# Moving the RMS-norm sum of squares from ScalarE to VectorE, re-spacing the norm steps in the plan, and thinning the semaphores of the mixer units

A Trainium2 kernel in raw Bass, reviewed for correctness before it was run.

## The reference

~~~python
import numpy as np
import jax
import jax.numpy as jnp
def _softmax(x, axis=-1):
    return jax.nn.softmax(x, axis=axis)
def _gelu(x):
    return jax.nn.gelu(x, approximate=True)
def _silu(x):
    return jax.nn.silu(x)
def _sigmoid(x):
    return jax.nn.sigmoid(x)
def _layernorm(x, axis=-1, eps=1e-05):
    m = jnp.mean(x, axis=axis, keepdims=True)
    v = jnp.var(x, axis=axis, keepdims=True)
    return (x - m) / jnp.sqrt(v + eps)
def _scatter_add(tgt, idx, src, axis=0):
    return tgt.at[idx].add(src)
def _segment_sum(src, seg, n):
    return jax.ops.segment_sum(src, seg, n)
kernel_name = 'mk_seq_preln_d1_jaxref_r4_5f5f25'
def setup_inputs(seed: int=0):
    np.random.seed(seed)
    _w = jnp.asarray
    def _L0_attn_setup():
        import jax, jax.numpy as jnp
        import numpy as np
        from jax import lax
        D_MODEL = 512
        D_INNER = 1024
        D_CONV = 4
        B, T = (4, 512)
        def _rmsnorm(h):
            n = jnp.sqrt(jnp.sum(h * h, axis=-1, keepdims=True))
            return h / jnp.maximum(n, 1e-12) * h.shape[-1] ** 0.5
        def _mamba_fallback(h, W_in, conv_w, conv_b, W_out):
            xz = jnp.einsum('btd,ed->bte', h, W_in)
            xp, z = jnp.split(xz, 2, axis=-1)
            xc = lax.conv_general_dilated(xp.transpose(0, 2, 1), conv_w, window_strides=(1,), padding=[(D_CONV - 1, 0)], dimension_numbers=('NCH', 'OIH', 'NCH'), feature_group_count=D_INNER) + conv_b[None, :, None]
            xc = xc.transpose(0, 2, 1)
            y = jax.nn.silu(xc) * jax.nn.silu(z)
            return jnp.einsum('bte,de->btd', y, W_out)
        key = jax.random.key(seed)
        ks = jax.random.split(key, 7)
        std = 0.02
        return {'x': jax.random.normal(ks[0], (B, T, D_MODEL), jnp.float32), 'W_in': jax.random.normal(ks[1], (2 * D_INNER, D_MODEL), jnp.float32) * std, 'conv_w': jax.random.normal(ks[2], (D_INNER, 1, D_CONV), jnp.float32) * std, 'conv_b': jnp.zeros((D_INNER,), jnp.float32), 'W_out': jax.random.normal(ks[3], (D_MODEL, D_INNER), jnp.float32) * std, 'W_mlp1': jax.random.normal(ks[4], (4 * D_MODEL, D_MODEL), jnp.float32) * std, 'W_mlp2': jax.random.normal(ks[5], (D_MODEL, 4 * D_MODEL), jnp.float32) * std}
    _L0_attn_in = _L0_attn_setup()
    def _L0_ffn_setup():
        import jax, jax.numpy as jnp
        import numpy as np
        E = 16
        D = 512
        H = 352
        HS = 2 * 352
        TOP_K = 6
        ROUTE_SCALE = 1.0
        key = jax.random.key(seed)
        ks = jax.random.split(key, 16)
        s = 0.02
        return {'x': jax.random.normal(ks[0], (4, 256, D), dtype=jnp.float32), 'gate_w': jax.random.normal(ks[1], (E, D), dtype=jnp.float32) * s, 'gate_b': jax.random.normal(ks[2], (E,), dtype=jnp.float32) * s, 'w1': jax.random.normal(ks[3], (E, H, D), dtype=jnp.float32) * s, 'b1': jax.random.normal(ks[4], (E, H), dtype=jnp.float32) * s, 'w2': jax.random.normal(ks[5], (E, D, H), dtype=jnp.float32) * s, 'b2': jax.random.normal(ks[6], (E, D), dtype=jnp.float32) * s, 'w3': jax.random.normal(ks[7], (E, H, D), dtype=jnp.float32) * s, 'b3': jax.random.normal(ks[8], (E, H), dtype=jnp.float32) * s, 'ws1': jax.random.normal(ks[9], (HS, D), dtype=jnp.float32) * s, 'bs1': jax.random.normal(ks[10], (HS,), dtype=jnp.float32) * s, 'ws2': jax.random.normal(ks[11], (D, HS), dtype=jnp.float32) * s, 'bs2': jax.random.normal(ks[12], (D,), dtype=jnp.float32) * s, 'ws3': jax.random.normal(ks[13], (HS, D), dtype=jnp.float32) * s, 'bs3': jax.random.normal(ks[14], (HS,), dtype=jnp.float32) * s}
    _L0_ffn_in = _L0_ffn_setup()
    _d = {'L0_attn_x': _L0_attn_in['x'], 'L0_attn_W_in': _L0_attn_in['W_in'], 'L0_attn_conv_w': _L0_attn_in['conv_w'], 'L0_attn_conv_b': _L0_attn_in['conv_b'], 'L0_attn_W_out': _L0_attn_in['W_out'], 'L0_attn_W_mlp1': _L0_attn_in['W_mlp1'], 'L0_attn_W_mlp2': _L0_attn_in['W_mlp2'], 'L0_ffn_gate_w': _L0_ffn_in['gate_w'], 'L0_ffn_gate_b': _L0_ffn_in['gate_b'], 'L0_ffn_w1': _L0_ffn_in['w1'], 'L0_ffn_b1': _L0_ffn_in['b1'], 'L0_ffn_w2': _L0_ffn_in['w2'], 'L0_ffn_b2': _L0_ffn_in['b2'], 'L0_ffn_w3': _L0_ffn_in['w3'], 'L0_ffn_b3': _L0_ffn_in['b3'], 'L0_ffn_ws1': _L0_ffn_in['ws1'], 'L0_ffn_bs1': _L0_ffn_in['bs1'], 'L0_ffn_ws2': _L0_ffn_in['ws2'], 'L0_ffn_bs2': _L0_ffn_in['bs2'], 'L0_ffn_ws3': _L0_ffn_in['ws3'], 'L0_ffn_bs3': _L0_ffn_in['bs3']}
    _x0 = _d['L0_attn_x']
    _d['L0_attn_x'] = jax.random.normal(jax.random.fold_in(jax.random.key(seed), 1), (4, 512, 512), dtype=_x0.dtype)
    del _x0
    return _d
def reference(L0_attn_x, L0_attn_W_in, L0_attn_conv_w, L0_attn_conv_b, L0_attn_W_out, L0_attn_W_mlp1, L0_attn_W_mlp2, L0_ffn_gate_w, L0_ffn_gate_b, L0_ffn_w1, L0_ffn_b1, L0_ffn_w2, L0_ffn_b2, L0_ffn_w3, L0_ffn_b3, L0_ffn_ws1, L0_ffn_bs1, L0_ffn_ws2, L0_ffn_bs2, L0_ffn_ws3, L0_ffn_bs3):
    def _L0_attn_ref(x, W_in, conv_w, conv_b, W_out, W_mlp1, W_mlp2):
        import jax, jax.numpy as jnp
        import numpy as np
        from jax import lax
        D_MODEL = 512
        D_INNER = 1024
        D_CONV = 4
        B, T = (4, 512)
        def _rmsnorm(h):
            n = jnp.sqrt(jnp.sum(h * h, axis=-1, keepdims=True))
            return h / jnp.maximum(n, 1e-12) * h.shape[-1] ** 0.5
        def _mamba_fallback(h, W_in, conv_w, conv_b, W_out):
            xz = jnp.einsum('btd,ed->bte', h, W_in)
            xp, z = jnp.split(xz, 2, axis=-1)
            xc = lax.conv_general_dilated(xp.transpose(0, 2, 1), conv_w, window_strides=(1,), padding=[(D_CONV - 1, 0)], dimension_numbers=('NCH', 'OIH', 'NCH'), feature_group_count=D_INNER) + conv_b[None, :, None]
            xc = xc.transpose(0, 2, 1)
            y = jax.nn.silu(xc) * jax.nn.silu(z)
            return jnp.einsum('bte,de->btd', y, W_out)
        h = _rmsnorm(x)
        x = x + _mamba_fallback(h, W_in, conv_w, conv_b, W_out)
        h = _rmsnorm(x)
        m = jnp.einsum('bte,de->btd', jax.nn.relu(jnp.einsum('btd,ed->bte', h, W_mlp1)), W_mlp2)
        return x + m
    def _L0_ffn_ref(x, gate_w, gate_b, w1, b1, w2, b2, w3, b3, ws1, bs1, ws2, bs2, ws3, bs3):
        import jax, jax.numpy as jnp
        import numpy as np
        E = 16
        D = 512
        H = 352
        HS = 2 * 352
        TOP_K = 6
        ROUTE_SCALE = 1.0
        shape = x.shape
        xf = x.reshape(-1, shape[-1])
        scores = xf @ gate_w.T
        probs = jax.nn.softmax(scores.astype(jnp.float32), axis=-1)
        biased = probs + gate_b
        _, idx = jax.lax.top_k(biased, TOP_K)
        weights = jnp.take_along_axis(probs, idx, axis=1) * ROUTE_SCALE
        weights = weights.astype(x.dtype)
        onehot = jax.nn.one_hot(idx, E, dtype=weights.dtype)
        cw = jnp.einsum('tk,tke->te', weights, onehot)
        def expert_step(y, params):
            W1, B1, W2, B2, W3, B3, c = params
            h = jax.nn.silu(xf @ W1.T + B1) * (xf @ W3.T + B3)
            out = h @ W2.T + B2
            return (y + c[:, None] * out, None)
        y0 = jnp.zeros_like(xf)
        y, _ = jax.lax.scan(expert_step, y0, (w1, b1, w2, b2, w3, b3, cw.T))
        z = jax.nn.silu(xf @ ws1.T + bs1) * (xf @ ws3.T + bs3) @ ws2.T + bs2
        return (y + z).reshape(shape)
    x = L0_attn_x
    x = x + _L0_attn_ref(_layernorm(x, axis=-1), L0_attn_W_in, L0_attn_conv_w, L0_attn_conv_b, L0_attn_W_out, L0_attn_W_mlp1, L0_attn_W_mlp2)
    x = x + _L0_ffn_ref(_layernorm(x, axis=-1), L0_ffn_gate_w, L0_ffn_gate_b, L0_ffn_w1, L0_ffn_b1, L0_ffn_w2, L0_ffn_b2, L0_ffn_w3, L0_ffn_b3, L0_ffn_ws1, L0_ffn_bs1, L0_ffn_ws2, L0_ffn_bs2, L0_ffn_ws3, L0_ffn_bs3)
    return x
_drawn_inputs = setup_inputs
def setup_inputs(seed=0):
    import zlib
    import numpy as np
    out = dict(_drawn_inputs(seed))
    spreads = {'L0_attn_conv_b': (0.0, 0.8)}
    factors = {'L0_attn_W_in': 8.0,
     'L0_attn_conv_w': 8.0,
     'L0_attn_W_out': 8.0,
     'L0_ffn_gate_w': 8.0,
     'L0_ffn_gate_b': 8.0,
     'L0_ffn_w1': 8.0,
     'L0_ffn_b1': 25.444,
     'L0_ffn_w2': 8.0,
     'L0_ffn_b2': 196.486,
     'L0_ffn_w3': 8.0,
     'L0_ffn_b3': 26.255,
     'L0_ffn_bs1': 64.0,
     'L0_ffn_bs2': 146.506,
     'L0_ffn_bs3': 64.0,
     'L0_ffn_ws1': 8.0,
     'L0_ffn_ws2': 8.0,
     'L0_ffn_ws3': 8.0}
    for name, (base, spread) in spreads.items():
        noise = np.random.default_rng([zlib.crc32(name.encode()), seed]).standard_normal(out[name].shape)
        drawn = base * np.exp(spread * noise) if base else spread * noise
        out[name] = jnp.asarray(drawn.astype(out[name].dtype))
    for name, factor in factors.items():
        out[name] = (out[name] * factor).astype(out[name].dtype)
    return out
~~~

## The kernel before

This version passed the check below.

Parts that the change does not touch are left out, as marked.

~~~python
from contextlib import ExitStack
import concourse.bass as bass
from concourse import mybir
F32 = mybir.dt.float32
F16 = mybir.dt.float16
I32 = mybir.dt.int32
U32 = mybir.dt.uint32
ALU = mybir.AluOpType
ACT = mybir.ActivationFunctionType
AX = mybir.AxisListType
P = 128
D = 512
KD = D // P
T = 2048
NB = 4
TB = T // NB
NT = TB // P
TAPS = 4
E = 16
TOP = 6
HE = 352
SHARED = 2
NTS = 3
SLOT = NTS * P
MAX_SLOTS = -(-T // SLOT)
N_SLOTS = (TOP * T + E * (SLOT - 1)) // SLOT
PER = 3
SHARED_UNITS = (3, 3)
WS = 64.0
EPS = 1e-5
FLOOR = -3.0e38
TAKEN = -3.3e38
MIX, MLP, SHARED = range(3)
UP = 2 * KD * P
COLS = {MIX: UP + D, MLP: UP + 2 * D, SHARED: UP + D}
WCOLS = 4 * COLS[MLP]
XG = WCOLS - KD * SLOT
PASSES = ((0, 0), (0, 1), (1, 0))
HSLOTS = 3
ROWBUFS = 8
FIRST_SLOTS = [min(N_SLOTS, (TOP * T + (E - TOP + k + 1) * (SLOT - 1)) // SLOT) for k in range(TOP)]
EARLY_FROM = FIRST_SLOTS[0] + 1
EARLY_ADDS = 2
def plan():
    per = {(MIX, 0): 4, (MIX, 1): 4, (MLP, 0): 4, (MLP, 1): 4, (SHARED, 0): SHARED_UNITS[0],
           (SHARED, 1): SHARED_UNITS[1]}
    units = [(ph, g, b, c, c == n - 1) for (ph, g), n in per.items() for b in range(NB) for c in range(n)]
    at = {u[:4]: n for n, u in enumerate(units)}
    ahead = at[SHARED, 1, 0, 0]
    before, after = ({n: [] for n in range(ahead + 2)} for _ in range(2))
    before[0] += [("T", 0, 0, 0), ("T", 0, 0, 1), ("split", 1)]
    after[0] += [("split", 2), ("stats", 1)]
    after[1] += [("split", 3), ("center", 1)]
    after[2].append(("scale", 0, 1))
    before[3].append(("T", 0, 1, 0))
    after[3].append(("T", 0, 1, 1))
    for b in range(2, NB):
        u = at[MIX, 0, b, 0]
        after[u - 6].append(("stats", b))
        after[u - 5].append(("center", b))
        after[u - 4].append(("scale", 0, b))
        before[u - 2].append(("T", 0, b, 0))
        before[u - 1].append(("T", 0, b, 1))
    for b in range(NB):
        last = at[MIX, 1, b, 3]
        after[last + 2].append(("scale", 1, b))
        before[last + 4].append(("T", 1, b, 0))
        before[last + 5].append(("T", 1, b, 1))
        after[at[MLP, 0, b, 1]].append(("X", b))
        last = at[MLP, 1, b, 3]
        after[last + 2].append(("final", b))
        for n, step in enumerate((("T", 2, b, 0), ("T", 2, b, 1), ("G", b), ("P", b))):
            before[last + 3 + n].append(step)
    for group in range(3):
# ... lines 75 to 78 left out
    after[ahead - 3].append(("rows",))
    first = 16 + SHARED_UNITS[0]
    for n, u in enumerate((ahead - 4, ahead - 3, ahead - 2, ahead, ahead + 1, ahead + 1)):
        after[u].append(("split", first + n))
    def down(n):
        return [("D", n), ("evac", n)] if units[n][4] else [("D", n)]
    steps = [("stats", 0), ("center", 0), ("scale", 0, 0), ("split", 0)]
    for n in range(ahead):
        steps += (down(n - 2) if n >= 2 else []) + before[n] + [("U", n)] + after[n]
    steps += [("RT", 0, 0)] + down(ahead - 2) + [("RT", 0, 1), ("RU", 0)] + after[ahead]
    steps += down(ahead - 1) + [("RU", 1)] + after[ahead + 1]
    r = PER * (N_SLOTS - 1)
    tail = [("RD", r), ("RU", r + 2), "adds", ("RD", r + 1), ("U", ahead), "adds", ("RD", r + 2),
# ... lines 92 to 101 left out
def layer(nc, x, w_mix, w_mlp, w_shared, w_moe, conv, gate_w, gate_b, out_bias, out):
# ... lines 103 to 105 left out
    N_ITEMS = len(items)
    SLOT_ITEMS = 2 + PER
    N_LOOP = N_SLOTS - 1
    tail_items = [s for s in tail if s[0] in ("U", "RU")]
    item_of.update({s: N_ITEMS + SLOT_ITEMS * N_LOOP + n for n, s in enumerate(tail_items)})
    N_SPLITS = 16 + SHARED_UNITS[0]
    R_UNITS = PER * N_SLOTS
    run_of, run = {}, 0
    for n, unit in enumerate(units):
        run_of[n] = run
        run += unit[4]
        if n + 1 == N_AHEAD:
            N_RUNS = run
            run += N_SLOTS
    assert N_LOOP % 2 == 0 and 2 * PER % HSLOTS == 0 and max(SHARED_UNITS) <= PER
    def seq(u):
        return u if u < N_AHEAD else u + R_UNITS
    def gated(u):
        return u if units[u][0] == MIX else seq(u) - 32
    R0 = N_AHEAD - 32
    f_rows = nc.dram_tensor("f_rows", [T, D], F32, kind="Internal").ap()
    y_rows = nc.dram_tensor("y_rows", [N_SLOTS * SLOT, D], F32, kind="Internal").ap()
    token_at = nc.dram_tensor("token_at", [E * T, 1], I32, kind="Internal").ap()
    slot_dram = nc.dram_tensor("slot_dram", [P, 2], I32, kind="Internal").ap()
    with ExitStack() as ctx:
        def sb(name, shape, dt=F32):
            return ctx.enter_context(nc.sbuf_tensor(name, shape, dt))
        def sem(name):
            return ctx.enter_context(nc.semaphore(name))
# ... lines 135 to 144 left out
        h32 = sb("h32", [P, TB])
        xpad = sb("xpad", [P, 2, TAPS - 1 + TB + 1])
        ident = sb("ident", [P, P])
        convp = sb("convp", [P, 8, TAPS + 1])
        stats = sb("stats", [P, NT, 6])
        mv = sb("mv", [P, NT, 2])
        small = sb("small", [P, 8, NT])
        gate32 = sb("gate32", [P, KD, E])
        gate16 = sb("gate16", [P, 2, KD, E], F16)
        gbias = sb("gbias", [P, E])
        score = sb("score", [P, NT, E])
        prob = sb("prob", [P, NT, E])
        biased = sb("biased", [P, NT, E + 2])
# ... lines 158 to 191 left out
        ring = ctx.enter_context(nc.psum_tensor("ring", [P, 4, TB], F32))
        downs = ctx.enter_context(nc.psum_tensor("downs", [P, NT, D], F32))
# ... lines 194 to 207 left out
        now_ready = sem("now_ready")
        filled = sem("filled")
        tile_done = sem("tile_done")
        w_high = sem("w_high")
        sqrt_done = sem("sqrt_done")
        exp_done = sem("exp_done")
        act_step = sem("act_step")
        x_used = sem("x_used")
        final_ready = sem("final_ready")
        gate_high = sem("gate_high")
        t_high = sem("t_high")
        xp_ready = sem("xp_ready")
        silu_ready = sem("silu_ready")
# ... lines 221 to 231 left out
        gate_ready = sem("gate_ready")
        cw_ready = sem("cw_ready")
        conv_ready = sem("conv_ready")
        places_ready = sem("places_ready")
        slots_ready = sem("slots_ready")
        got_used = sem("got_used")
        h32_ready = sem("h32_ready")
        h_ready = sem("h_ready")
        acc_added = sem("acc_added")
        dve_step = sem("dve_step")
        def got(n):
            c0 = PER * COLS[SHARED] + n % 2 * 2 * D
            return weights[:, n % ROWBUFS // 4, n // 2 % 2, c0:c0 + 2 * D].bitcast(F32)
# ... lines 245 to 269 left out
        def tiles(n):
            routed = min(max(n - N_AHEAD, 0), R_UNITS)
            return NT * (n - routed) + NTS * routed
        def sums(run):
            routed = min(max(run - N_RUNS, 0), N_SLOTS)
            return NT * (run - routed) + NTS * routed
        def t_item(n, b, h):
            return item_of[("T", n, b, h)]
        def unit_weights(u):
# ... lines 279 to 282 left out
        def _(sp):
            def load_x(b):
                sp.dma_start(xin, x[b * TB:(b + 1) * TB, :].rearrange("(t p) d -> p t d", p=P)).then_inc(x_loaded, 16)
            def load_w(w, source):
                if w >= 2:
# ... lines 288 to 290 left out
            for dst, src in ((convp[:], conv), (gate32[:], gate_w), (gbias[:], gate_b.partition_broadcast(P)),
                             (ob[:], out_bias)):
                sp.dma_start(dst, src).then_inc(const_loaded, 16)
            x_after = {3: 1, 4: 2, 6: 3, 8: 4, 14: 5, 15: 6, 16: 7}
            def store_f(b):
# ... lines 296 to 298 left out
            for w in range(N_SPLITS):
                load_w(w, w_mix[w] if w < 8 else w_mlp[w - 8] if w < 16 else w_shared[w - 16])
                if w in x_after:
                    n = x_after[w]
                    if n <= NB:
                        sp.wait_ge(x_used, n)
                    else:
                        sp.wait_ge(x_added, n - NB)
# ... lines 307 to 323 left out
            def store_slot(s):
                sp.wait_ge(acc_added, s * NTS + (NT * N_RUNS + NTS))
                dst = y_rows.rearrange("(q p) d -> p q d", p=P)[:, bass.ds(s * NTS, NTS), :]
                sp.dma_start(dst, yout[:]).then_inc(stored, 16)
# ... lines 328 to 340 left out
            for b in range(NB):
                for t in range(NT):
                    sp.wait_ge(acc_added, sums(N_RUNS + N_SLOTS + b) + t + 1)
                    sp.wait_ge(got_used, (TOP - 1) * NB * NT + b * NT + t + 1)
                    r = b * TB + t * P
                    sp.dma_start(out[r:r + P, :], acc[:, b, t, :]).then_inc(out_stored, 16)
            sp.wait_ge(out_stored, 16 * NB * NT)
        @block.gpsimd
        def _(pool):
# ... lines 350 to 368 left out
            for b in range(NB):
                pool.wait_ge(places_ready, b + 1)
                for t in range(NT):
                    for k in range(TOP):
                        pool.indirect_dma_start(
                            token_at, bass.IndirectOffsetOnAxis(ap=table_i[:, b, t, k:k + 1].bitcast(U32), axis=0),
                            token_no[:, b * NT + t:b * NT + t + 1], None).then_inc(table_set, 16)
            pool.wait_ge(table_set, 16 * (1 + NB * NT * TOP))
            pool.dma_start(tokens[:, 0:E * T // P], token_at.rearrange("(p q) a -> p (q a)", p=P)).then_inc(tokens_loaded, 16)
# ... lines 378 to 417 left out
        def _(pe):
# ... lines 419 to 439 left out
            def slot_for(item):
                if item >= 2:
                    pe.wait_ge(freed, item - 1)
                return item % 2
            def transpose_rows(slot, source, h, n_tiles=NT):
                for k in range(2):
                    for t in range(n_tiles):
                        d0 = (2 * h + k) * P
                        tr = pe.transpose(ring[:, 2 * slot + k, t * P:(t + 1) * P], source[:, t, d0:d0 + P], ident[:])
                    tr.then_inc(filled, 1)
            def up_unit(step):
                u = step[1]
                ph, g, b, c, _ = units[u]
                s = slot_for(item_of[step])
                if g == 0 and c == 0:
                    pe.wait_ge(freed, t_item(ph, b, 1) + 1)
                if b == 0:
                    if ph != SHARED:
# ... lines 458 to 465 left out
            def down_unit(u):
                ph, g, b, c, last = units[u]
                if ph == MLP:
                    pe.wait_ge(freed, item_of[("U", u)] + 1)
                else:
                    pe.wait_ge(h_ready, gated(u) + 1)
                biased = last and (ph, g) == (SHARED, 0)
                if biased:
                    pe.wait_ge(freed, item_of[("P", b)] + 1)
                down(seq(u) % HSLOTS, 1 + (ph == MLP), *unit_weights(u), c == 0, last,
                     sums_read(run_of[u]) if run_of[u] else None, bias_of=b if biased else None)
            def transpose_slot(t, l, h):
                item = t * (2 * SLOT_ITEMS) + (N_ITEMS + SLOT_ITEMS * l + h)
                pe.wait_ge(freed, item - 1)
                par = (l + 1) % 2
                pe.wait_ge(rows_loaded[par], t * (16 * NTS) + 16 * NTS * ((l + 1) // 2 + 1))
                transpose_rows((N_ITEMS + SLOT_ITEMS * l + h) % 2, rows[:, par], h, NTS)
            def up_slot(t, item, n):
                pe.wait_ge(freed, t * (2 * SLOT_ITEMS) + (item - 1))
                pe.wait_ge(w_ready, t * (2 * PER) + (N_SPLITS + n + 1))
                buf = (n // PER + 1) % 2
                up(item % 2, buf, n % PER * COLS[SHARED],
                   lambda px, k: weights[:, buf, px, XG + k * SLOT:XG + (k + 1) * SLOT], SLOT)
            def down_slot(t, n):
                pe.wait_ge(h_ready, t * (2 * PER) + (R0 + n + 1))
                c = n % PER
                down((N_AHEAD + n) % HSLOTS, 1, (n // PER + 1) % 2, c * COLS[SHARED], c == 0, c == PER - 1,
                     [t * (2 * NTS) + (NT * N_RUNS + NTS * (n // PER - 1) + k + 1) for k in range(NTS)], NTS)
            def walk(order):
                for step in order:
# ... lines 496 to 508 left out
                    elif kind == "G":
                        b = step[1]
                        s = slot_for(item_of[step])
                        pe.wait_ge(freed, t_item(2, b, 1) + 1)
                        pe.wait_ge(gate_ready, 1)
                        for t in range(NT):
# ... lines 515 to 519 left out
                            if t % 2:
                                mm.then_inc(filled, 1)
                    elif kind == "P":
                        s = slot_for(item_of[step])
# ... lines 524 to 529 left out
                        pe.matmul(ring[:, 2 * s, NT * E:(NT + 1) * E], ones16[:], prior16[:, NT, :],
                                  start=True, stop=True).then_inc(filled, 1)
                        pe.wait_ge(cw_ready, step[1] + 1)
                        for t in range(NT):
                            tr = pe.transpose(ring[0:E, 2 * s + 1, t * P:(t + 1) * P], cw[:, t, :], ident[:])
                        tr.then_inc(filled, 1)
                    elif kind == "RT":
                        s = slot_for(item_of[step])
                        pe.wait_ge(rows_loaded[0], 16 * NTS)
                        transpose_rows(s, rows[:, 0], step[2], NTS)
                    elif kind == "RU":
                        if step[1] == 0:
                            pe.wait_ge(freed, item_of[("RT", 0, 1)] + 1)
                        up_slot(0 if step[1] < 2 else N_LOOP // 2,
                                item_of[step] if step[1] < 2 else N_ITEMS, step[1] % (2 * PER))
# ... lines 545 to 562 left out
        def _(act):
            roots = 0
            exps = 0
            centers = 0
            def root():
                nonlocal roots
                roots += 1
                act.wait_ge(sqrt_in, roots)
                act.activation(small[:, 1, :], small[:, 0, :], ACT.Sqrt).then_inc(sqrt_done, 1)
            act_steps = 0
            def link(ins):
                nonlocal act_steps
                act_steps += 1
                ins.then_inc(act_step, 1)
                act.wait_ge(act_step, act_steps)
            def centered(src, dst):
                nonlocal centers
                centers += 1
                act.wait_ge(center_ready, centers)
                for t in range(NT):
                    ins = act.activation(dst[:, t, :], src[:, t, :], ACT.Identity, scale=small[:, 2, t:t + 1],
                                         bias=small[:, 3, t:t + 1])
                return ins
            def norms(n, b):
                if n or b:
                    before = (n, b - 1) if b else (n - 1, NB - 1)
                    act.wait_ge(filled, 2 * t_item(*before, 1) + 2)
                for t in range(NT):
                    ins = act.activation(nat[:, t, :], acc[:, b, t, :], ACT.Square, accum_out=small[:, 4, t:t + 1])
                link(ins)
                act.activation(small[:, 5, :], small[:, 4, :], ACT.Sqrt).then_inc(sqrt_done, 1)
            def split_high(stage, loads, free_at, buf, base, cols):
                act.wait_ge(w_loaded[stage], loads)
                if free_at is not None:
                    act.wait_ge(tile_done, free_at)
                act.activation(weights[:, buf, 0, base:base + cols], staged[:, stage, 0:cols], ACT.Copy,
                               scale=WS).then_inc(w_high, 1)
            def gated_unit(fill, slot, silu_slot, bias, read, hslot, done, n_tok=TB):
                act.wait_ge(filled, fill)
                act.activation(sil[:, silu_slot, 0:n_tok], ring[:, 2 * slot, 0:n_tok], ACT.Silu, scale=1 / WS,
                               bias=bias).then_inc(silu_ready, 1)
                act.wait_ge(freed, read)
                act.wait_ge(tile_done, done)
                act.activation(hidden[:, hslot, 0, 0, 0:n_tok], tmp[:, silu_slot, 0:n_tok], ACT.Copy,
                               scale=1 / WS).then_inc(h_high, 1)
            def transposed_slot(t, l, h):
                c0 = N_ITEMS + SLOT_ITEMS * l + h
                act.wait_ge(filled, t * (4 * SLOT_ITEMS) + (2 * c0 + 2))
                x0 = XG + 2 * h * SLOT
                act.activation(weights[:, l % 2, 0, x0:x0 + 2 * SLOT].rearrange("p (k t) -> p k t", k=2),
# ... lines 613 to 623 left out
            def copy_slot(t, l):
                act.wait_ge(stored, t * 32 + 16 * (NB + l))
                for k in range(NTS):
                    act.wait_ge(tile_done, t * (2 * PER * NTS) + (tiles(N_AHEAD + PER * l + 2) + k + 1))
                    act.activation(yout[:, k, :], downs[:, k, :], ACT.Copy, scale=1 / WS).then_inc(acc_added, 1)
            def walk(order):
                nonlocal exps
                for step in order:
                    kind = step[0]
                    if kind == "split":
                        w = step[1]
                        buf, j, cols = split_place(w)
                        split_high(w % 2, 16 * (w // 2 + 1), split_after(w) or None, buf, j * cols, cols)
                    elif kind == "stats":
                        root()
                    elif kind == "center":
                        link(centered(xin, acc[:, step[1]]))
                        norms(0, step[1])
                        act.sem_inc(x_used, 1)
                    elif kind == "final":
                        b = step[1]
                        if b:
                            act.wait_ge(filled, 2 * t_item(2, b - 1, 1) + 2)
                            act.wait_ge(stored, 16 * b)
                        centered(acc[:, b], nat).then_inc(final_ready, 1)
                    elif kind == "T":
                        _, n, b, h = step
                        s = item_of[step] % 2
                        act.wait_ge(filled, 2 * item_of[step] + 2)
                        act.activation(xt[:, b, 0, 2 * h:2 * h + 2, :], ring[:, 2 * s:2 * s + 2, :],
                                       ACT.Copy).then_inc(t_high, 1)
                    elif kind == "U":
                        u = step[1]
                        ph, g, b, c, _ = units[u]
                        item = item_of[step]
                        s = item % 2
                        if ph == MIX:
                            act.wait_ge(filled, 2 * item + 1)
                            if u >= 2:
                                act.wait_ge(conv_ready, u - 1)
                            act.activation(xpad[:, u % 2, TAPS - 1:TAPS - 1 + TB], ring[:, 2 * s, :], ACT.Copy,
                                           scale=1 / WS).then_inc(xp_ready, 1)
                            if u >= 2:
                                act.wait_ge(h32_ready, u - 1)
                            cc = 4 * g + c
                            act.activation(tmp[:, u % 2, :], ring[:, 2 * s, :], ACT.Identity,
                                           scale=convp[:, cc, TAPS - 1:TAPS], bias=convp[:, cc, TAPS:TAPS + 1])
                            act.wait_ge(filled, 2 * item + 2)
                            act.activation(sil[:, u % 2, :], ring[:, 2 * s + 1, :], ACT.Silu,
                                           scale=1 / WS).then_inc(silu_ready, 1)
                            act.wait_ge(conv_ready, u + 1)
                            act.activation(tmp[:, u % 2, :], tmp[:, u % 2, :], ACT.Silu).then_inc(conv_silu, 1)
                            act.wait_ge(h32_ready, u + 1)
                            if u >= HSLOTS:
                                act.wait_ge(tile_done, tiles(u - HSLOTS + 1))
                            act.activation(hidden[:, u % HSLOTS, 0, 0, :], h32[:], ACT.Copy).then_inc(h_high, 1)
                        elif ph == MLP:
                            act.wait_ge(filled, 2 * item + 2)
                            act.wait_ge(tile_done, tiles(u - HSLOTS + 1))
                            act.activation(hidden[:, u % HSLOTS, 0, :, :], ring[:, 2 * s:2 * s + 2, :],
                                           ACT.Relu).then_inc(h_high, 1)
                        else:
                            gated_unit(2 * item + 1, s, gated(u) % 2, ebias[:, 0, c, 0:1], item + 1,
                                       seq(u) % HSLOTS, tiles(seq(u) - HSLOTS + 1))
                    elif kind == "evac" and units[step[1]][:2] == (MIX, 1):
                        act.wait_ge(acc_added, sums(run_of[step[1]] + 1))
                        norms(1, units[step[1]][2])
                    elif kind == "evac" and units[step[1]][:2] == (MLP, 1):
                        root()
                    elif kind == "G":
                        exps += 1
                        act.wait_ge(exp_in, exps)
                        act.activation(prob[:], score[:], ACT.Exp).then_inc(exp_done, 1)
# ... lines 697 to 705 left out
            def transposed_first(item, h):
                act.wait_ge(filled, 2 * item + 2)
                x0 = XG + 2 * h * SLOT
                act.activation(weights[:, 1, 0, x0:x0 + 2 * SLOT].rearrange("p (k t) -> p k t", k=2),
                               ring[:, 2 * (item % 2):2 * (item % 2) + 2, 0:SLOT], ACT.Copy).then_inc(t_high, 1)
            act.wait_ge(const_loaded, 64)
            act.activation(gate16[:, 0], gate32[:], ACT.Copy, scale=WS).then_inc(gate_high, 1)
            act.wait_ge(const_scaled, 1)
            walk(steps)
# ... lines 715 to 728 left out
        def _(dve):
            steps_done = 0
            roots = 0
            def link(ins):
                nonlocal steps_done
                steps_done += 1
                ins.then_inc(dve_step, 1)
                dve.wait_ge(dve_step, steps_done)
            def root():
                nonlocal roots
                roots += 1
                dve.wait_ge(sqrt_done, roots)
            def split_low(stage, buf, base, cols, high, bias):
                dve.wait_ge(w_high, high)
                if bias is not None:
                    dve.tensor_copy(bias[:, 0:1], staged[:, stage, cols:cols + 1])
                    dve.tensor_scalar(bias[:, 1:2], staged[:, stage, cols + 1:cols + 2], WS, None, ALU.mult)
                dve.scalar_tensor_tensor(out=weights[:, buf, 1, base:base + cols], in0=staged[:, stage, 0:cols],
                                         scalar=WS, in1=weights[:, buf, 0, base:base + cols], op0=ALU.mult,
                                         op1=ALU.subtract).then_inc(w_ready, 1)
            def statistics(src):
                for t in range(NT):
                    ins = dve.bn_stats(stats[:, t, :], src[:, t, :])
# ... lines 752 to 754 left out
                link(ins)
                dve.tensor_scalar(small[:, 0, :], mv[:, :, 1], EPS, None, ALU.add).then_inc(sqrt_in, 1)
            def center():
                root()
                link(dve.reciprocal(small[:, 2, :], small[:, 1, :]))
                dve.scalar_tensor_tensor(out=small[:, 3, :], in0=mv[:, :, 0], scalar=-1.0, in1=small[:, 2, :],
                                         op0=ALU.mult, op1=ALU.mult).then_inc(center_ready, 1)
            def scale_rows(src):
                root()
                link(dve.tensor_scalar(small[:, 6, :], small[:, 5, :], 1e-12, None, ALU.max))
                link(dve.reciprocal(small[:, 7, :], small[:, 6, :]))
                for t in range(NT):
                    ins = dve.tensor_scalar(nat[:, t, :], src[:, t, :], small[:, 7, t:t + 1], float(D) ** 0.5,
                                            ALU.mult, ALU.mult)
                ins.then_inc(nat_ready, 1)
            def mixer_unit(u, item):
                cc = 4 * units[u][1] + units[u][3]
                dve.wait_ge(xp_ready, u + 1)
                dve.wait_ge(silu_ready, u + 1)
                for tap in range(TAPS - 1):
                    ins = dve.scalar_tensor_tensor(out=tmp[:, u % 2, :], in0=xpad[:, u % 2, tap:tap + TB],
                                                   scalar=convp[:, cc, tap:tap + 1], in1=tmp[:, u % 2, :],
                                                   op0=ALU.mult, op1=ALU.add)
                    if tap == 0:
                        ins.then_inc(freed, 1)
                        dve.wait_ge(freed, item + 1)
                    elif tap < TAPS - 2:
                        link(ins)
                ins.then_inc(conv_ready, 1)
                dve.wait_ge(conv_silu, u + 1)
                dve.tensor_tensor(h32[:], tmp[:, u % 2, :], sil[:, u % 2, :], ALU.mult).then_inc(h32_ready, 1)
                dve.wait_ge(h_high, u + 1)
                dve.tensor_tensor(hidden[:, u % HSLOTS, 1, 0, :], h32[:], hidden[:, u % HSLOTS, 0, 0, :],
                                  ALU.subtract).then_inc(h_ready, 1)
            def gated_unit(fill, slot, silu_at, silu_slot, bias, hslot, high, n_tok=TB):
                dve.wait_ge(filled, fill)
                dve.wait_ge(silu_ready, silu_at)
                dve.scalar_tensor_tensor(out=tmp[:, silu_slot, 0:n_tok], in0=ring[:, 2 * slot + 1, 0:n_tok],
                                         scalar=bias, in1=sil[:, silu_slot, 0:n_tok], op0=ALU.add, op1=ALU.mult).then_inc(freed, 1)
                dve.wait_ge(h_high, high)
                dve.scalar_tensor_tensor(out=hidden[:, hslot, 1, 0, 0:n_tok], in0=tmp[:, silu_slot, 0:n_tok],
                                         scalar=1 / WS, in1=hidden[:, hslot, 0, 0, 0:n_tok], op0=ALU.mult,
                                         op1=ALU.subtract).then_inc(h_ready, 1)
            def gate(b, item):
                s = item % 2
                dve.wait_ge(filled, 2 * item + 2)
                dve.tensor_scalar(score[:].rearrange("p (a t) e -> p a (t e)", a=2),
                                  ring[:, 2 * s:2 * s + 2, 0:2 * E], 1 / WS, None, ALU.mult).then_inc(freed, 1)
                dve.wait_ge(freed, item + 1)
                link(dve.tensor_reduce(small[:, 0, :], score[:], AX.X, ALU.max))
                dve.tensor_tensor(score[:], score[:], small[:, 0, :].unsqueeze(2).to_broadcast([P, NT, E]),
# ... lines 806 to 820 left out
                link(dve.tensor_tensor(mask[:], marked[:, :, 0:E], biased[:, :, 0:E], ALU.not_equal))
                dve.tensor_tensor(cw[:], mask[:], prob[:], ALU.mult).then_inc(cw_ready, 1)
                if b:
                    dve.wait_ge(filled, 2 * item_of[("P", b - 1)] + 2)
                    link(dve.tensor_copy(prior16[:, 0, :], prior16[:, NT, :]))
                dve.tensor_copy(mask16[:], mask[:])
                for t in range(NT):
                    ins = dve.tensor_tensor(prior16[:, t + 1, :], prior16[:, t, :], mask[:, t, :], ALU.add)
                    if t + 1 < NT:
                        link(ins)
                ins.then_inc(mask_ready, 1)
            def running_sum(src, bufs):
                step = 1
                for n in range(4):
# ... lines 835 to 839 left out
            def places(b, item):
                s = item % 2
                link(dve.memset(cwt(b), 1.0))
                dve.wait_ge(filled, 2 * item + 2)
                if b == NB - 1:
                    dve.tensor_copy(count[:], ring[:, 2 * s, NT * E:(NT + 1) * E])
                dve.tensor_copy(cwt(b)[0:E, :], ring[0:E, 2 * s + 1, :])
                dve.tensor_tensor(place[:], ring[:, 2 * s, 0:NT * E].rearrange("p (t e) -> p t e", t=NT),
                                  first_place[:].unsqueeze(1).to_broadcast([P, NT, E]), ALU.add).then_inc(freed, 1)
                dve.wait_ge(freed, item + 1)
                upto_here = running_sum(mask[:], (rank[:, 0], rank[:, 1]))
                dve.wait_ge(cw_ready, b + 1)
                link(dve.tensor_tensor(rank[:, 0], upto_here, mask[:], ALU.mult))
                def picked(src, dst):
                    for k in range(TOP):
                        link(dve.scalar_tensor_tensor(out=pick[:, k % 2], in0=rank[:, 0], scalar=float(k + 1),
# ... lines 856 to 862 left out
                dve.scalar_tensor_tensor(out=table_i[:, b], in0=low_i[:], scalar=float(E * T // P), in1=high_i[:],
                                         op0=ALU.mult, op1=ALU.add).then_inc(places_ready, 1)
                picked(cw, weight_k)
                if b == NB - 1:
                    slot_table()
            def slot_table():
# ... lines 869 to 887 left out
                dve.tensor_copy(slot_i[:, 0:1], slot_f[:, 3:4])
                dve.tensor_scalar(slot_i[:, 1:2], slot_f[:, 0:1], float(PER), None, ALU.mult).then_inc(slots_ready, 1)
            def out_rows():
                eq = h32[:, 0:NT * TOP * E].rearrange("p (n e) -> p n e", e=E)
# ... lines 892 to 901 left out
            def transposed_low(item, s, high, buf, h):
                dve.wait_ge(t_high, high)
                x0 = XG + 2 * h * SLOT
                parts = [weights[:, buf, p, x0:x0 + 2 * SLOT].rearrange("p (k t) -> p k t", k=2) for p in range(2)]
                dve.tensor_tensor(parts[1], ring[:, 2 * s:2 * s + 2, 0:SLOT], parts[0], ALU.subtract).then_inc(freed, 1)
            def unit_slot(t, item, n):
                gated_unit(t * (4 * SLOT_ITEMS) + (2 * item + 2), item % 2, t * (2 * PER) + (R0 + n + 1), (R0 + n) % 2,
                           ebias[:, (n // PER + 1) % 2, n % PER, 1:2], (N_AHEAD + n) % HSLOTS,
                           t * (2 * PER) + (N_AHEAD + n + 1), SLOT)
            def split_slot(t, n):
                w = N_SPLITS + n
                buf = (n // PER + 1) % 2
                split_low(w % 2, buf, n % PER * COLS[SHARED], COLS[SHARED], t * (2 * PER) + (w + 1),
                          ebias[:, buf, n % PER])
            adds = 0
            def add_output(n):
# ... lines 918 to 922 left out
                dve.scalar_tensor_tensor(out=acc[:, b, t, :], in0=got(n), scalar=weight_k[:, b, t, k:k + 1],
                                         in1=acc[:, b, t, :], op0=ALU.mult, op1=ALU.add).then_inc(got_used, 1)
                adds = n + 1
            def walk(order):
                for step in order:
# ... lines 928 to 931 left out
                        split_low(w % 2, buf, j * cols, cols, w + 1, ebias[:, buf, j] if w >= 16 else None)
                    elif kind == "stats":
                        dve.wait_ge(x_loaded, 16 * (step[1] + 1))
                        statistics(xin)
                    elif kind in ("center", "final"):
                        center()
                    elif kind == "scale":
                        scale_rows(acc[:, step[2]])
                    elif kind == "X":
                        b = step[1]
                        dve.wait_ge(x_loaded, 16 * (NB + b + 1))
                        dve.tensor_tensor(acc[:, b], acc[:, b], xin, ALU.add).then_inc(x_added, 1)
                        dve.wait_ge(x_added, b + 1)
                    elif kind == "T":
# ... lines 946 to 948 left out
                        dve.tensor_tensor(xt[:, b, 1, 2 * h:2 * h + 2, :], ring[:, 2 * s:2 * s + 2, :],
                                          xt[:, b, 0, 2 * h:2 * h + 2, :], ALU.subtract).then_inc(freed, 1)
                    elif kind == "U":
                        u = step[1]
# ... lines 953 to 957 left out
                        elif ph == MLP:
                            dve.wait_ge(h_high, u + 1)
                            dve.scalar_tensor_tensor(out=hidden[:, u % HSLOTS, 1, :, :],
                                                     in0=ring[:, 2 * s:2 * s + 2, :], scalar=0.0,
                                                     in1=hidden[:, u % HSLOTS, 0, :, :], op0=ALU.max,
                                                     op1=ALU.subtract).then_inc(freed, 1)
                        else:
                            gated_unit(2 * item + 2, s, gated(u) + 1, gated(u) % 2, ebias[:, 0, c, 1:2],
                                       seq(u) % HSLOTS, seq(u) + 1)
                    elif kind == "evac":
                        u = step[1]
                        ph, g, b, c, _ = units[u]
                        scale = 1 / WS ** 2 if ph == MLP else 1 / WS
                        if adds:
                            dve.wait_ge(got_used, adds)
                        for t in range(NT):
                            dve.wait_ge(tile_done, tiles(seq(u)) + t + 1)
                            dve.scalar_tensor_tensor(out=acc[:, b, t, :], in0=downs[:, t, :], scalar=scale,
                                                     in1=acc[:, b, t, :], op0=ALU.mult, op1=ALU.add
                                                     ).then_inc(acc_added, 1)
                        dve.wait_ge(acc_added, sums(run_of[u] + 1))
                        if (ph, g) == (MLP, 1):
                            statistics(acc[:, b])
# ... lines 981 to 1050 left out
def kernel(**inputs):
# ... lines 1052 to 1056 left out
    args = [nc.dram_tensor(n, v.shape, F32, kind="ExternalInput").ap() for n, v in arrays.items()]
    args.append(nc.dram_tensor("out", (T, D), F32, kind="ExternalOutput").ap())
# ... lines 1059 to 1062 left out
~~~

## The change

The sum of squares behind each RMS norm moves from ScalarE `Square` activations to a VectorE `tensor_tensor_reduce`, as a step of its own called "squares". Its root goes through the same `sqrt_in`/`sqrt_done` exchange and the same columns of `small` as the layer-norm root. The plan spreads stats, center, squares and scale over more units so that neither engine stalls in one long step. In the mixer units, `freed` moves to the final product and takes over from `h32_ready`, while `xp_ready` and `conv_silu` cover what `silu_ready` covered, so counts of `silu_ready` drop by `N_MIX`.

~~~diff
--- before.py
+++ after.py
@@ -47,26 +47,29 @@
     units = [(ph, g, b, c, c == n - 1) for (ph, g), n in per.items() for b in range(NB) for c in range(n)]
     at = {u[:4]: n for n, u in enumerate(units)}
     ahead = at[SHARED, 1, 0, 0]
     before, after = ({n: [] for n in range(ahead + 2)} for _ in range(2))
-    before[0] += [("T", 0, 0, 0), ("T", 0, 0, 1), ("split", 1)]
-    after[0] += [("split", 2), ("stats", 1)]
-    after[1] += [("split", 3), ("center", 1)]
-    after[2].append(("scale", 0, 1))
+    before[0] += [("T", 0, 0, 0), ("T", 0, 0, 1), ("split", 1), ("stats", 1)]
+    after[0] += [("split", 2), ("center", 1)]
+    after[1] += [("split", 3), ("squares", 0, 1)]
+    after[2] += [("scale", 0, 1), ("stats", 2)]
     before[3].append(("T", 0, 1, 0))
-    after[3].append(("T", 0, 1, 1))
+    after[3] += [("T", 0, 1, 1), ("center", 2), ("squares", 0, 2)]
+    after[4].append(("scale", 0, 2))
+    after[5].append(("stats", 3))
+    after[6].append(("center", 3))
+    after[7].append(("squares", 0, 3))
+    after[8].append(("scale", 0, 3))
     for b in range(2, NB):
         u = at[MIX, 0, b, 0]
-        after[u - 6].append(("stats", b))
-        after[u - 5].append(("center", b))
-        after[u - 4].append(("scale", 0, b))
         before[u - 2].append(("T", 0, b, 0))
         before[u - 1].append(("T", 0, b, 1))
     for b in range(NB):
         last = at[MIX, 1, b, 3]
-        after[last + 2].append(("scale", 1, b))
-        before[last + 4].append(("T", 1, b, 0))
-        before[last + 5].append(("T", 1, b, 1))
+        after[last + 2].append(("squares", 1, b))
+        after[last + 3].append(("scale", 1, b))
+        before[last + 5].append(("T", 1, b, 0))
+        before[last + 6].append(("T", 1, b, 1))
         after[at[MLP, 0, b, 1]].append(("X", b))
         last = at[MLP, 1, b, 3]
         after[last + 2].append(("final", b))
         for n, step in enumerate((("T", 2, b, 0), ("T", 2, b, 1), ("G", b), ("P", b))):
@@ -81,9 +84,9 @@
     for n, u in enumerate((ahead - 4, ahead - 3, ahead - 2, ahead, ahead + 1, ahead + 1)):
         after[u].append(("split", first + n))
     def down(n):
         return [("D", n), ("evac", n)] if units[n][4] else [("D", n)]
-    steps = [("stats", 0), ("center", 0), ("scale", 0, 0), ("split", 0)]
+    steps = [("stats", 0), ("center", 0), ("squares", 0, 0), ("scale", 0, 0), ("split", 0)]
     for n in range(ahead):
         steps += (down(n - 2) if n >= 2 else []) + before[n] + [("U", n)] + after[n]
     steps += [("RT", 0, 0)] + down(ahead - 2) + [("RT", 0, 1), ("RU", 0)] + after[ahead]
     steps += down(ahead - 1) + [("RU", 1)] + after[ahead + 1]
@@ -117,13 +120,14 @@
         if n + 1 == N_AHEAD:
             N_RUNS = run
             run += N_SLOTS
     assert N_LOOP % 2 == 0 and 2 * PER % HSLOTS == 0 and max(SHARED_UNITS) <= PER
+    N_MIX, N_MLP = (sum(unit[0] == kind for unit in units) for kind in (MIX, MLP))
     def seq(u):
         return u if u < N_AHEAD else u + R_UNITS
     def gated(u):
-        return u if units[u][0] == MIX else seq(u) - 32
-    R0 = N_AHEAD - 32
+        return u if units[u][0] == MIX else seq(u) - N_MLP
+    R0 = N_AHEAD - N_MLP
     f_rows = nc.dram_tensor("f_rows", [T, D], F32, kind="Internal").ap()
     y_rows = nc.dram_tensor("y_rows", [N_SLOTS * SLOT, D], F32, kind="Internal").ap()
     token_at = nc.dram_tensor("token_at", [E * T, 1], I32, kind="Internal").ap()
     slot_dram = nc.dram_tensor("slot_dram", [P, 2], I32, kind="Internal").ap()
@@ -147,9 +151,9 @@
         ident = sb("ident", [P, P])
         convp = sb("convp", [P, 8, TAPS + 1])
         stats = sb("stats", [P, NT, 6])
         mv = sb("mv", [P, NT, 2])
-        small = sb("small", [P, 8, NT])
+        small = sb("small", [P, 6, NT])
         gate32 = sb("gate32", [P, KD, E])
         gate16 = sb("gate16", [P, 2, KD, E], F16)
         gbias = sb("gbias", [P, E])
         score = sb("score", [P, NT, E])
@@ -210,9 +214,8 @@
         tile_done = sem("tile_done")
         w_high = sem("w_high")
         sqrt_done = sem("sqrt_done")
         exp_done = sem("exp_done")
-        act_step = sem("act_step")
         x_used = sem("x_used")
         final_ready = sem("final_ready")
         gate_high = sem("gate_high")
         t_high = sem("t_high")
@@ -234,9 +237,8 @@
         conv_ready = sem("conv_ready")
         places_ready = sem("places_ready")
         slots_ready = sem("slots_ready")
         got_used = sem("got_used")
-        h32_ready = sem("h32_ready")
         h_ready = sem("h_ready")
         acc_added = sem("acc_added")
         dve_step = sem("dve_step")
         def got(n):
@@ -568,30 +570,16 @@
                 nonlocal roots
                 roots += 1
                 act.wait_ge(sqrt_in, roots)
                 act.activation(small[:, 1, :], small[:, 0, :], ACT.Sqrt).then_inc(sqrt_done, 1)
-            act_steps = 0
-            def link(ins):
-                nonlocal act_steps
-                act_steps += 1
-                ins.then_inc(act_step, 1)
-                act.wait_ge(act_step, act_steps)
             def centered(src, dst):
                 nonlocal centers
                 centers += 1
                 act.wait_ge(center_ready, centers)
                 for t in range(NT):
                     ins = act.activation(dst[:, t, :], src[:, t, :], ACT.Identity, scale=small[:, 2, t:t + 1],
                                          bias=small[:, 3, t:t + 1])
                 return ins
-            def norms(n, b):
-                if n or b:
-                    before = (n, b - 1) if b else (n - 1, NB - 1)
-                    act.wait_ge(filled, 2 * t_item(*before, 1) + 2)
-                for t in range(NT):
-                    ins = act.activation(nat[:, t, :], acc[:, b, t, :], ACT.Square, accum_out=small[:, 4, t:t + 1])
-                link(ins)
-                act.activation(small[:, 5, :], small[:, 4, :], ACT.Sqrt).then_inc(sqrt_done, 1)
             def split_high(stage, loads, free_at, buf, base, cols):
                 act.wait_ge(w_loaded[stage], loads)
                 if free_at is not None:
                     act.wait_ge(tile_done, free_at)
@@ -633,14 +621,12 @@
                     if kind == "split":
                         w = step[1]
                         buf, j, cols = split_place(w)
                         split_high(w % 2, 16 * (w // 2 + 1), split_after(w) or None, buf, j * cols, cols)
-                    elif kind == "stats":
+                    elif kind in ("stats", "squares"):
                         root()
                     elif kind == "center":
-                        link(centered(xin, acc[:, step[1]]))
-                        norms(0, step[1])
-                        act.sem_inc(x_used, 1)
+                        centered(xin, acc[:, step[1]]).then_inc(x_used, 1)
                     elif kind == "final":
                         b = step[1]
                         if b:
                             act.wait_ge(filled, 2 * t_item(2, b - 1, 1) + 2)
@@ -659,22 +645,21 @@
                         s = item % 2
                         if ph == MIX:
                             act.wait_ge(filled, 2 * item + 1)
                             if u >= 2:
-                                act.wait_ge(conv_ready, u - 1)
+                                act.wait_ge(freed, item_of[("U", u - 2)] + 1)
                             act.activation(xpad[:, u % 2, TAPS - 1:TAPS - 1 + TB], ring[:, 2 * s, :], ACT.Copy,
-                                           scale=1 / WS).then_inc(xp_ready, 1)
-                            if u >= 2:
-                                act.wait_ge(h32_ready, u - 1)
+                                           scale=1 / WS)
                             cc = 4 * g + c
                             act.activation(tmp[:, u % 2, :], ring[:, 2 * s, :], ACT.Identity,
-                                           scale=convp[:, cc, TAPS - 1:TAPS], bias=convp[:, cc, TAPS:TAPS + 1])
+                                           scale=convp[:, cc, TAPS - 1:TAPS], bias=convp[:, cc, TAPS:TAPS + 1]
+                                           ).then_inc(xp_ready, 1)
                             act.wait_ge(filled, 2 * item + 2)
                             act.activation(sil[:, u % 2, :], ring[:, 2 * s + 1, :], ACT.Silu,
-                                           scale=1 / WS).then_inc(silu_ready, 1)
+                                           scale=1 / WS)
                             act.wait_ge(conv_ready, u + 1)
                             act.activation(tmp[:, u % 2, :], tmp[:, u % 2, :], ACT.Silu).then_inc(conv_silu, 1)
-                            act.wait_ge(h32_ready, u + 1)
+                            act.wait_ge(freed, item + 1)
                             if u >= HSLOTS:
                                 act.wait_ge(tile_done, tiles(u - HSLOTS + 1))
                             act.activation(hidden[:, u % HSLOTS, 0, 0, :], h32[:], ACT.Copy).then_inc(h_high, 1)
                         elif ph == MLP:
@@ -684,11 +669,8 @@
                                            ACT.Relu).then_inc(h_high, 1)
                         else:
                             gated_unit(2 * item + 1, s, gated(u) % 2, ebias[:, 0, c, 0:1], item + 1,
                                        seq(u) % HSLOTS, tiles(seq(u) - HSLOTS + 1))
-                    elif kind == "evac" and units[step[1]][:2] == (MIX, 1):
-                        act.wait_ge(acc_added, sums(run_of[step[1]] + 1))
-                        norms(1, units[step[1]][2])
                     elif kind == "evac" and units[step[1]][:2] == (MLP, 1):
                         root()
                     elif kind == "G":
                         exps += 1
@@ -758,32 +740,36 @@
                 root()
                 link(dve.reciprocal(small[:, 2, :], small[:, 1, :]))
                 dve.scalar_tensor_tensor(out=small[:, 3, :], in0=mv[:, :, 0], scalar=-1.0, in1=small[:, 2, :],
                                          op0=ALU.mult, op1=ALU.mult).then_inc(center_ready, 1)
+            def squares(n, b):
+                if n or b:
+                    before = (n, b - 1) if b else (n - 1, NB - 1)
+                    dve.wait_ge(filled, 2 * t_item(*before, 1) + 2)
+                for t in range(NT):
+                    ins = dve.tensor_tensor_reduce(nat[:, t, :], acc[:, b, t, :], acc[:, b, t, :], 1.0, 0.0, ALU.mult,
+                                                   ALU.add, small[:, 0, t:t + 1])
+                ins.then_inc(sqrt_in, 1)
             def scale_rows(src):
                 root()
-                link(dve.tensor_scalar(small[:, 6, :], small[:, 5, :], 1e-12, None, ALU.max))
-                link(dve.reciprocal(small[:, 7, :], small[:, 6, :]))
+                link(dve.tensor_scalar(small[:, 4, :], small[:, 1, :], 1e-12, None, ALU.max))
+                link(dve.reciprocal(small[:, 5, :], small[:, 4, :]))
                 for t in range(NT):
-                    ins = dve.tensor_scalar(nat[:, t, :], src[:, t, :], small[:, 7, t:t + 1], float(D) ** 0.5,
+                    ins = dve.tensor_scalar(nat[:, t, :], src[:, t, :], small[:, 5, t:t + 1], float(D) ** 0.5,
                                             ALU.mult, ALU.mult)
                 ins.then_inc(nat_ready, 1)
             def mixer_unit(u, item):
                 cc = 4 * units[u][1] + units[u][3]
                 dve.wait_ge(xp_ready, u + 1)
-                dve.wait_ge(silu_ready, u + 1)
                 for tap in range(TAPS - 1):
                     ins = dve.scalar_tensor_tensor(out=tmp[:, u % 2, :], in0=xpad[:, u % 2, tap:tap + TB],
                                                    scalar=convp[:, cc, tap:tap + 1], in1=tmp[:, u % 2, :],
                                                    op0=ALU.mult, op1=ALU.add)
-                    if tap == 0:
-                        ins.then_inc(freed, 1)
-                        dve.wait_ge(freed, item + 1)
-                    elif tap < TAPS - 2:
+                    if tap < TAPS - 2:
                         link(ins)
                 ins.then_inc(conv_ready, 1)
                 dve.wait_ge(conv_silu, u + 1)
-                dve.tensor_tensor(h32[:], tmp[:, u % 2, :], sil[:, u % 2, :], ALU.mult).then_inc(h32_ready, 1)
+                dve.tensor_tensor(h32[:], tmp[:, u % 2, :], sil[:, u % 2, :], ALU.mult).then_inc(freed, 1)
                 dve.wait_ge(h_high, u + 1)
                 dve.tensor_tensor(hidden[:, u % HSLOTS, 1, 0, :], h32[:], hidden[:, u % HSLOTS, 0, 0, :],
                                   ALU.subtract).then_inc(h_ready, 1)
             def gated_unit(fill, slot, silu_at, silu_slot, bias, hslot, high, n_tok=TB):
@@ -904,9 +890,9 @@
                 x0 = XG + 2 * h * SLOT
                 parts = [weights[:, buf, p, x0:x0 + 2 * SLOT].rearrange("p (k t) -> p k t", k=2) for p in range(2)]
                 dve.tensor_tensor(parts[1], ring[:, 2 * s:2 * s + 2, 0:SLOT], parts[0], ALU.subtract).then_inc(freed, 1)
             def unit_slot(t, item, n):
-                gated_unit(t * (4 * SLOT_ITEMS) + (2 * item + 2), item % 2, t * (2 * PER) + (R0 + n + 1), (R0 + n) % 2,
+                gated_unit(t * (4 * SLOT_ITEMS) + (2 * item + 2), item % 2, t * (2 * PER) + (R0 - N_MIX + n + 1), (R0 + n) % 2,
                            ebias[:, (n // PER + 1) % 2, n % PER, 1:2], (N_AHEAD + n) % HSLOTS,
                            t * (2 * PER) + (N_AHEAD + n + 1), SLOT)
             def split_slot(t, n):
                 w = N_SPLITS + n
@@ -934,8 +920,13 @@
                         dve.wait_ge(x_loaded, 16 * (step[1] + 1))
                         statistics(xin)
                     elif kind in ("center", "final"):
                         center()
+                    elif kind == "squares":
+                        _, n, b = step
+                        if n == 0:
+                            dve.wait_ge(x_used, b + 1)
+                        squares(n, b)
                     elif kind == "scale":
                         scale_rows(acc[:, step[2]])
                     elif kind == "X":
                         b = step[1]
@@ -961,9 +952,9 @@
                                                      in0=ring[:, 2 * s:2 * s + 2, :], scalar=0.0,
                                                      in1=hidden[:, u % HSLOTS, 0, :, :], op0=ALU.max,
                                                      op1=ALU.subtract).then_inc(freed, 1)
                         else:
-                            gated_unit(2 * item + 2, s, gated(u) + 1, gated(u) % 2, ebias[:, 0, c, 1:2],
+                            gated_unit(2 * item + 2, s, gated(u) - N_MIX + 1, gated(u) % 2, ebias[:, 0, c, 1:2],
                                        seq(u) % HSLOTS, seq(u) + 1)
                     elif kind == "evac":
                         u = step[1]
                         ph, g, b, c, _ = units[u]
~~~

## The check

The check is the build for the chip, then a run in the instruction-level simulator with its race detector on. The run must end, and the outputs must be finite and agree with the reference within bounds. The ways it can end:

A. it passes
B. a data race: two accesses to the same memory (SBUF, PSUM or DRAM) that nothing orders, a PSUM bank conflict among them
C. a semaphore race: a wait that different increments can meet, or an increment or clear that is not ordered with a wait and can change what the wait sees
D. deadlock or hang: instructions wait on each other for ever, whether the build finds the cycle, the simulator stops, or the run times out
E. NaN or inf turns up in an output or on the way
F. wrong values: finite, but they differ from the reference by more than the check allows
G. a read of memory that was never written or still holds another tile's data, or an access out of bounds
H. the build refuses the kernel: no space, an operand or instruction that the hardware rules do not allow, or a check of the builder such as low-precision accumulation
I. the chip stops the program with an error

## The review, before the run

**Shared root columns.** `small[:, 0]` and `small[:, 1]` now serve both norms, so only one root may be in flight.
- The plan gives stats0, center0, squares00, scale00; stats1 in before[0], center1 after[0], squares01 after[1], scale01 then stats2 after[2]; center2 and squares02 after[3], scale02 after[4]; stats3 after[5], center3 after[6], squares03 after[7], scale03 after[8].
- Every producer is followed by its own `root()` before the next producer.
- squares(1,b) fall at after[21, 25, 29, 33] and their scales one unit later. MLP statistics start at step 53, and gates come later still.
- ScalarE calls `root()` for "stats", "squares" and the MLP evac in the same order: 4+4+4+4 on each side.

**`small[:, 2]`, `small[:, 3]`.** `center()` for b overwrites what `centered` read for b-1. VectorE has already passed `dve.wait_ge(x_used, b + 1)` of the previous squares. Safe.

**`nat`.** `squares` waits on `filled` for the previous second transpose. T(0,0,1) is in before[0], T(0,1,1) is first in after[3], T(0,2,1) is in before[7], and T(1,b,1) at last+6 precedes squares(1,b+1) in after[last+6]. Scale at last+3 precedes the transpose at last+5. Safe.

**`acc`.** For n=0 the `x_used` wait covers ScalarE's write. For n=1 the evac itself ends with `dve.wait_ge(acc_added, sums(run_of[u] + 1))`. X(0) at after[33] follows scale(1,0) at after[22]. Safe.

**Mixer buffers.**
- `xp_ready` now sits on the Identity activation, behind the `xpad` copy on the same engine. `conv_silu` sits behind the `sil` write.
- Taps 0 and 1 are both linked, and tap 2 raises `conv_ready`.
- `freed` is raised after the read of `tmp` and `sil`, so ScalarE's `item_of[("U", u - 2)] + 1` wait covers `xpad`, `tmp` and `sil`.
- `h32` is protected by `h_high` before the next unit.
- Ring banks are released later than before, after all ScalarE reads of them, so there is no PSUM conflict. `freed` still rises once per item in order.

**`silu_ready` counts.** `N_MIX` = `N_MLP` = 32 and `N_AHEAD` = 76. The first shared unit waits for 64-32-32+1 = 1. Twelve shared units precede the routed ones, and `R0 - N_MIX + 1` = 13. The last group starts at 13 + `R_UNITS`. `h_ready` keeps the old numbering, correctly, because mixer units still raise it.

**Deadlock through the loads.** `load_x(1)` follows `load_w(3)`, whose two-deep staging needs split 1. The new stats1 stands just after split 1. `load_x(2)` needs split 2 and center1, both in after[0], ahead of stats2.

`load_x(3)` follows `load_w(6)`, which needs split 4. Stats3 moved from after[6] to after[5], so split 4 must come earlier, and its line is not shown. If the three groups are placed with period 16, split 12 must already precede X(1) in after[37], because x block 5 loads after `load_w(14)`. That puts split 12 at after[36] or earlier and split 4 at after[4] or earlier. This closes the cycle, though by inference.

**Operands and numerics.** `small` shrinks to six rows and every visible index is at most 5. `tensor_tensor_reduce` takes fp32 SBUF operands that all start at partition 0, writes separate accumulator columns, and starts from 0.0. The result is the same sum as before. The 1e-12 floor and `sqrt(D)` scale are unchanged.

**Least trust.** The split 4/stats3 order and the builder's acceptance of the positional `tensor_tensor_reduce` call deserve the least. Behind them come unseen uses of rows 6 and 7 of `small`.

Chances: A 82%, B 4%, C 1%, D 5%, E 1%, F 2%, G 1%, H 4%, I 0%.

Forecast: A

## The result

The version passed the check.

## Which parts matter

Each of these was run through the same check:

- the change without its part at lines 214 to 593 (from `act_step = sem("act_step")`) of the kernel before: passed the check

## Why

The pass rests on each shared buffer keeping one clear handoff after semaphores were removed, and on every renumbered wait still matching its increments.

**The mixer's `tmp`.** ScalarE writes `xpad`, then `tmp`, and VectorE then accumulates the taps into `tmp` in place. Two waits once covered this: `xp_ready` for the pad copy and `silu_ready` for the later work. The wait on `silu_ready` is gone, so `xp_ready` moved from the pad copy to the `Identity` activation, the later of the two writes. Left on the pad copy, tap 0 could have met the `Identity` write of `tmp` with nothing between them.

**The taps.** Tap 0 used to be ordered before tap 1 by its `freed` increment and wait. That pair is gone, and `if tap < TAPS - 2: link(ins)` now links taps 0 and 1. Keeping the old `elif` alone would have left tap 1 reading `tmp` with no wait behind tap 0.

**`sil` and `h32`.** `conv_silu` follows the `sil` write on ScalarE, so `dve.wait_ge(conv_silu, u + 1)` covers both operands of the product. The product raises `freed`, and `act.wait_ge(freed, item + 1)` covers the read of `h32`. Two units later, `act.wait_ge(freed, item_of[("U", u - 2)] + 1)` covers reuse of `xpad`, `tmp` and `sil`.

**The later release of `ring`.** `freed` still rises once per item, now at the product, near the end of the unit. In the visible order PE reaches the up unit of n after the down unit of n-2, which already waits for `h_ready` of n-2. VectorE raises that after `freed`. `slot_for` waits for the item two back. Where a transpose stands between two units, that item is unit n-1, whose fills PE has already issued. In the visible order the later release therefore adds waits on earlier steps, and the run ended without a hang.

**Counts.** Mixer units no longer raise `silu_ready`. `N_MIX` and `N_MLP` are both 32. Unit 64 waits for 64 - 32 - 32 + 1 = 1. Twelve shared units come first, and the first routed unit waits for 44 - 32 + 1 = 13. Omitting `- N_MIX` in `unit_slot` would have asked for 45 when only 13 could arrive, which is a hang. `h_ready` keeps `R0 + n + 1`, since mixer units still raise it.

**The shared root columns.** Both norms use `small[:, 0]` and `small[:, 1]`. Each producer is followed by its own `root()` on VectorE before the next one. ScalarE runs one root for each step in `("stats", "squares")`, in the same order. A missing "squares" there would have shifted the pairing of roots.

**`acc` and `nat`.** `dve.wait_ge(x_used, b + 1)` orders the squares after ScalarE's centered rows. The `filled` wait moved with the squares and protects `nat` from the previous transposes. ScalarE still has its own wait on `filled` in the "T" step of the second norm's last block, so `final` may reuse `nat`.

**Loads.** `stats` of block 1 stands after `("split", 1)`. Block 1 is loaded after weight load 3, whose staging half is the one split 1 reads. In the reverse order VectorE would probably have waited on a load that was itself waiting for split 1. That variant was not run, and the staging wait is among the lines left out.

The run with the part at lines 214 to 593 left out also passed. That span includes the removed `act_step`, `link` and `norms`, which nothing visible in the new walk calls. It shows the clean-up is not needed for the pass, and says nothing about the handoffs above. None of the slips named here was run.

## On a chip

The simulator pass does not settle whether the new sum of squares and the ScalarE roots keep the same accuracy on a chip: the Trainium skill, "ScalarE: Activation LUTs", gives `Sqrt` a loose table budget and advises measuring it. That `xp_ready` on the second activation also covers the `xpad` copy leans on ScalarE's strict FIFO order, which the Trainium skill states in "PSUM — Partial Sum Buffer". That page speaks of queue order, and does not say that an earlier instruction's write has landed when a later one raises its semaphore. Nothing shown is a chip run of this kernel.

## The review in hindsight

The forecast was right. The deciding steps were to follow the removed waits to their replacements (`xp_ready` on the `Identity` activation, `conv_silu` for `sil`, `freed` for the reuse of `xpad`, `tmp` and `sil`) and to put numbers into the `silu_ready` waits: 1, 13 and 13 + `R_UNITS`.

It worked out the shared use of `small[:, 0]` and `small[:, 1]` step by step from the plan, where a change that reuses columns is easy to get wrong.

There are three gaps. It named `h_high` as the guard on overwriting `h32`, but not `act.wait_ge(freed, item + 1)`, which now orders ScalarE's read of it. It noted that `ring` is released later and that `freed` still rises in order, but did not trace whether the later release could close a cycle through PE and ScalarE. The step order answers it for the visible code: the down unit of n-2 stands ahead of the up unit of n, and where a transpose moves the ring wait to unit n-1, that unit is still an earlier step. It also checked `nat` only against VectorE's writers and the transposes. ScalarE's `final` writes `nat` too, and ScalarE no longer waits on `filled` in `norms`. The "T" branch supplies that wait.

The placement of split 4 was inferred, because its line is left out, and the review said so. The pass agrees with that inference.

## What to carry to other kernels

When a semaphore is removed, list every access it ordered and point to the wait that orders each one now. The increment must come no earlier than the last write the reader depends on; check that the earlier writes have landed by then. Dependent steps on one engine other than TensorE that lost a wait need another wait or an explicit drain between them, unless a remaining wait already orders them.
When some units stop raising a counter, recompute every wait on it with numbers at the first and last unit of each group, and leave alone the counters those units still raise.
When two uses come to share a scratch column, walk both engines' step orders to see that each result is consumed before the next is produced.
